# A change to a kernel

A Trainium2 kernel in raw Bass. Each change is traced through the code before it is run; then its result is given, and at the end why.

## The inputs

From the reference program:

~~~python
kernel_name = 'mk_recurrent_d2_jaxref_r8_0c68e0'
~~~

The reference program's inputs, by name, type and shape:

~~~text
L0_attn_x: float32 [16, 256, 128]
L0_attn_W: float32 [512, 128]
L0_attn_b: float32 [512]
L0_attn_ln_w: float32 [128]
L0_attn_ln_b: float32 [128]
L0_ffn_W_in: float32 [21840, 128]
L0_ffn_b_in: float32 [21840]
L0_ffn_W_out: float32 [128, 21840]
L1_attn_Wq: float32 [128, 128]
L1_attn_Wk: float32 [128, 128]
L1_attn_Wv: float32 [128, 128]
L1_attn_conv_q: float32 [128, 4]
L1_attn_conv_k: float32 [128, 4]
L1_attn_conv_v: float32 [128, 4]
L1_attn_Wb: float32 [16, 128]
L1_attn_Wa: float32 [16, 128]
L1_attn_A_log: float32 [16]
L1_attn_dt_bias: float32 [16]
L1_attn_Wg: float32 [128, 128]
L1_attn_norm_w: float32 [8]
L1_attn_Wo: float32 [128, 128]
L1_ffn_wqkv: float32 [2, 128, 1536]
L1_ffn_q_scale: float32 [2, 64]
L1_ffn_k_scale: float32 [2, 64]
L1_ffn_wo: float32 [2, 512, 128]
L1_ffn_ln_g: float32 [2, 128]
L1_ffn_ln_b: float32 [2, 128]
L1_ffn_w1: float32 [2, 128, 682]
L1_ffn_b1: float32 [2, 682]
L1_ffn_w2: float32 [2, 341, 128]
L1_ffn_b2: float32 [2, 128]
~~~

## The kernel

This version passes the check below. Parts that the changes do not touch are left out, as marked.

~~~python
import math
from contextlib import ExitStack
import numpy as np
import concourse.bass as bass
from concourse import mybir
F32 = mybir.dt.float32
BF16 = mybir.dt.bfloat16
U32 = mybir.dt.uint32
I32 = mybir.dt.int32
ALU = mybir.AluOpType
ACT = mybir.ActivationFunctionType
AX = mybir.AxisListType
P = 128
B, T, D = 16, 256, 128
NT = B * T // P
GT = 4
GW = GT * P
NG = NT // GT
SG = GW // T
EPS = 1e-5
TREES, FAN, DEPTH = 4, 4, 5
TOP = 4
TOP_AT = [TREES * FAN * (FAN ** d - 1) // (FAN - 1) for d in range(TOP + 1)]
TOPW = TOP_AT[TOP]
PICK = TREES * FAN
ROW = 2 * FAN * D + FAN
NH, HD = 16, 8
# ... lines 28 to 30 left out
CT, CB = 64, 16
U0, A0, W0, K0, OPW = 0, 32, 48, 80, 112
LAYERS, HEADS, DH, WIN = 2, 8, 64, 64
INNER = HEADS * DH
HID = 341
HCH = [(0, 128), (128, 128), (256, 85)]
HB = 4
MASKED = -1e30
SLOTS = 3
# ... lines 40 to 44 left out
COLS = dict(b0=0, lnw=4, lnb=5, eps6=6, eps5=7, nw=8, lng=9, lnb1=11, b1=13, b2=25)
NCOL = 27
# ... lines 47 to 81 left out
    def __init__(self, ctx, nc, name, per=1):
        self.sem, self.per = ctx.semaphore(name), per
    def after(self, u, k=None):
        return u * self.per + (self.per if k is None else k)
class Chain:
    def __init__(self, ctx, nc, eng, name, per):
        self.sem, self.per, self.eng, self.n = ctx.semaphore(name), per, eng, 0
# ... lines 89 to 119 left out
def flat(ap):
    return ap.rearrange("p a b -> p (a b)")
RSQRT_OPS = 12
def rsqrt(dve, ch, out, v, add, half, bits, a, floor=None):
# ... lines 124 to 133 left out
def layer0_phase(nc, m, scr, a):
    with Phase(nc) as ctx:
        sb = lambda n, s, d=F32: ctx.enter_context(nc.sbuf_tensor(n, s, d))
        ps = lambda n, s, d=F32: ctx.enter_context(nc.psum_tensor(n, s, d))
        st = lambda n, per=1: Step(ctx, nc, n, per)
# ... lines 139 to 151 left out
        rows = {4: m["wide"][:].rearrange("p (s t x) -> p s t x", s=SLOTS, t=TREES), 5: sb("l0_rows5", [P, SLOTS, TREES, ROW])}
        pick = {L: sb(f"l0_pick{L}", [P, 2, PICK]) for L in (4, 5)}
# ... lines 154 to 166 left out
        S = ps("l0_S", [P, GT, 256])
        acc = [ps(f"l0_acc{k}", [P, GT, D]) for k in (0, 1)]
# ... lines 169 to 171 left out
        early, middle, late = ctx.semaphore("early_in"), ctx.semaphore("middle_in"), ctx.semaphore("late_in")
        consts, halved, padded = st("l0_consts"), st("bias_halved"), st("pad_zeroed")
# ... lines 174 to 180 left out
        got = m["got"]
        ctx.used += [g.sem for L in (4, 5) for g in got[L]]
        pick_ready = {L: st(f"pick{L}_ready") for L in (4, 5)}
# ... lines 184 to 190 left out
        acc_read, merged, xn1_ready = st("acc_read"), st("merged"), st("xn1_ready")
        m_turned, m_kept = st("m_turned"), st("m_kept")
# ... lines 193 to 198 stand in the diff
        ids = lambda ap: ap.rearrange("p j d -> p (j d)")
        on = lambda h: 0 <= h < NG
        grp = lambda r, lead: (r + lead) // GT if (r + lead) % GT == 0 and 0 <= (r + lead) // GT < NG else None
        SLICE = {}
        order = []
        for r in range(FIRST, LAST):
            SLICE[r] = []
            for lead, ks in ((4, range(8, 12)), (8, (0,)), (7, (1,)), (6, (2, 3)), (5, range(4, 8))):
# ... lines 207 to 217 left out
        def _(sp):
# ... lines 219 to 235 left out
            def keep_x(h):
                sp.wait_ge(merged.sem, merged.after(h))
                sp.dma_start(scr["x"].rearrange("(n p) d -> p n d", p=P)[:, h * GT:(h + 1) * GT, :], m["x_tok"][:, h * GT:(h + 1) * GT, :]).then_inc(m["x_stored"].sem, 16)
# ... lines 239 to 241 left out
            sp.wait_ge(gate_full.sem, gate_full.after(NG - 1))
            for k in rest:
                sp.dma_start(m[k], a[k]).then_inc(pre_in, 16)
# ... lines 245 to 250 stand in the diff
            for h in range(0, NG, 2):
                sp.wait_ge(z_kept.sem, z_kept.after(h + 1))
                bs = slice(h * SG, (h + 2) * SG)
                for n, x in enumerate("ab"):
                    sp.dma_start(scr[x][bs].rearrange("b h t -> h b t"), zst[n * NH:(n + 1) * NH, bs]).then_inc(z_stored.sem, 16)
            sp.wait_ge(pre_in, 16 * len(rest))
            sp.wait_ge(weights_in, 16 * len(WEIGHTS))
        @block.gpsimd
        def _(pool):
            ch = Chain(ctx, nc, pool, "l0_pool", 0)
            pool.wait_ge(early, 16 * len(EARLY0))
            pool.tensor_copy(pen16[:], w["pen"][:]).then_inc(consts.sem, 1)
            pool.tensor_scalar(halfb[:], m["cols"][:, COLS["b0"]:COLS["b0"] + 4], 0.5, None, ALU.mult).then_inc(halved.sem, 1)
# ... lines 264 to 266 left out
            def gather(L, r):
# ... lines 268 to 273 left out
                if r >= SLOTS:
                    pool.wait_ge(spread[L].sem, spread[L].after(r - SLOTS))
                for p in range(TREES):
                    pool.indirect_dma_start(rows[L][:, r % SLOTS, p, :], None, a[f"table{L}"],
                                            bass.IndirectOffsetOnAxis(ap=at[:, p:p + 1], axis=0)).then_inc(got[L][r % SLOTS].sem, 16)
            def sigmoids(h):
                pool.wait_ge(gate_kept.sem, gate_kept.after(h, 3))
                for z in (gi, gf):
                    pool.tensor_scalar(z[:], z[:], 0.5, 0.5, ALU.mult, ALU.add).then_inc(fi_ready.sem, 1)
            def scale(h):
                pool.wait_ge(n_ready.sem, n_ready.after(h))
                ch.link(pool.tensor_tensor(n_[:], n_[:], wide("lnw0"), ALU.mult))
                pool.tensor_tensor(n_[:], n_[:], wide("lnb0"), ALU.add).then_inc(affine.sem, 1)
# ... lines 287 to 306 left out
        def _(pe):
# ... lines 308 to 332 left out
            def gate(h, n):
# ... lines 334 to 364 left out
            def weigh(h, k):
                n, d = POS[h, k], level_of(k)
                pe.wait_ge(log_kept.sem, n + 1)
                wd = width_of(k)
# ... lines 369 to 390 left out
            def spread_rows(L, r):
                h, j = r // GT, r % GT
                out = acc[h % 2][:, j, :]
                if L == 4:
                    if j == 0 and h >= 2:
                        pe.wait_ge(acc_read.sem, acc_read.after(h - 2))
                    pe.wait_ge(ftop_kept.sem, ftop_kept.after(h))
                    pe.matmul(out, ftop[:, h % 2, j, :], m["ident"][:], start=(j == 0), stop=False, is_transpose=True, skip_group_check=True)
                for k in range(PICK):
# ... lines 400 to 402 left out
                    ins = pe.matmul(out, rows[L][:, r % SLOTS, p, (FAN + f) * D:(FAN + f + 1) * D], m["ident"][:],
                                    start=False, stop=(L == 5 and k == PICK - 1), is_transpose=True, skip_group_check=True)
                ins.then_inc(spread[L].sem, 1)
            def turn_f(h):
                pe.wait_ge(raised.sem, raised.after(h))
# ... lines 408 to 413 stand in the diff
                    pe.wait_ge(log_kept.sem, len(order))
                    pe.wait_ge(ftop_kept.sem, ftop_kept.after(NG - 1))
                    pe.wait_ge(gate_kept.sem, gate_kept.after(NG - 1))
# ... lines 417 to 421 left out
            pe.wait_ge(consts.sem, 1)
            for g in range(NG + 5):
# ... lines 424 to 442 left out
                if on(g - 2):
                    weigh(g - 2, 6)
                    gate(g - 2, 0)
# ... lines 446 to 451 stand in the diff
                    weigh(g - 2, 7)
                    weigh(g - 2, 8)
# ... lines 454 to 508 left out
        def _(act):
# ... lines 510 to 547 left out
            def gelu_top(h, k):
                n = POS[h, k]
                wd = width_of(k)
# ... lines 551 to 661 left out
        def _(dve):
            ch = Chain(ctx, nc, dve, "l0_dve", 0)
            four = lambda ap: ap.rearrange("p (a f) -> p a f", f=FAN)
            def dots(L, r):
# ... lines 666 to 670 left out
                for k in range(PICK):
                    row = rows[L][:, s, k // FAN, :]
                    z, bias = row[:, k % FAN * D:(k % FAN + 1) * D], row[:, 2 * FAN * D + k % FAN:2 * FAN * D + k % FAN + 1]
                    ins = dve.tensor_tensor_reduce(z, z, x, 1.0, bias, ALU.mult, ALU.add, accum_out=pick[L][:, r % 2, k:k + 1])
                ins.then_inc(pick_ready[L].sem, 1)
            def moves(at, tiles, best, hits, ranked, move, read=None):
                cols = tiles * TREES
# ... lines 678 to 739 left out
            def norms(r):
# ... lines 741 to 748 left out
                cols = []
# ... lines 750 to 775 left out
            for g in range(NG + 4):
# ... lines 777 to 803 left out
                if g == NG + 3:
# ... lines 805 to 808 left out
                    choose5(GT * (g - 3) + 2)
                if on(g - 1):
# ... lines 811 to 816 stand in the diff
    with Phase(nc) as ctx:
        sb = lambda n, s, d=F32: ctx.enter_context(nc.sbuf_tensor("pr_" + n, s, d))
        ps = lambda n: ctx.enter_context(nc.psum_tensor("pr_" + n, [P, GW], F32))
        st = lambda n, per=1: Step(ctx, nc, "pr_" + n, per)
        groups = [(c, g) for c in range(T // CT) for g in (0, 1)]
        N, NC = len(groups), CT // 2
        wj = {x: m[f"conv_{x}"] for x in "qkv"}
        stage = {x: sb(f"stage_{x}", [P, 2, B // 2, CT]) for x in "qkv"}
        Y = {x: sb(f"Y{x}", [P, 2, HD, CT]) for x in "qkv"}
        zz, soft = (m["qT"][:, k].rearrange("p (a g) t -> p a g t", a=2) for k in (0, 1))
# ... lines 827 to 829 left out
        sq, ss, lss, lnhd, one_ = sb("sq", [P, 2, CT, HD]), sb("ss", [P, 2, CT]), sb("lss", [P, 2, CT]), sb("lnhd", [P, 1]), sb("one", [P, 2])
# ... lines 831 to 834 left out
        qt, ow = (m["shared"][:, z:z + at2 - at1].rearrange("p (c n i g d) -> p c n i g d", c=2, i=2, n=NC, g=2) for z in (at1, at2))
        bank = [ps(f"ps{k}") for k in range(3)]
        K_ps, q_ps, tw_ps = ps("K"), ps("q"), ps("tw")
        z_ps = [ps(f"z{k}") for k in (0, 1)]
        rt_ps = z_ps[0][:, 0:2 * CT].rearrange("p (k t) -> p k t", k=2)
        th_ps = [z_ps[k][:, c0:c0 + HD * NC].rearrange("p (n d) -> p n d", d=HD) for k, c0 in ((1, 0), (0, 128))]
        mm_ps, L_ps = z_ps[1][:, 256:256 + CT + NC], z_ps[1][:, 384:384 + NC]
        mi_ps, m21_ps = mm_ps[:, 0:CT], mm_ps[:, CT:]
        projected, silued = st("projected", 3), st("silued", 3)
# ... lines 844 to 850 stand in the diff
        late, kept = st("late_weights", 16), m["ops_stored"]
        abs_ready, e_ready, log_ready, part_ready, neg_exp, neg_ready = (st(k) for k in ("abs_ready", "e_ready", "log_ready", "part_ready", "neg_exp", "neg_ready"))
        sp_ready, al_ready, be_ready, gates_ready = st("sp_ready"), st("al_ready"), st("be_ready"), st("gates_ready")
        squared, ss_ready, logged, rooted, lnhd_set = st("squared"), st("ss_ready"), st("ss_logged"), st("rooted"), st("lnhd_set")
        K_kept, A_kept, m_kept = st("K_kept"), st("A_kept"), st("m_kept")
        K_ready, Q_ready, W_ready, L_ready, U_ready, m_ready = (st(k + "_ready") for k in ("K", "Q", "W", "L", "U", "m"))
        dve_done, pool_done = st("dve_done"), st("pool_done")
        gate_buf = [m[x].rearrange("p a k t -> p (a k t)")[:, k * GW:(k + 1) * GW] for x in ("qT", "kT") for k in range(4)]
# ... lines 859 to 866 left out
        one = lambda ap: ap.unsqueeze(2).broadcast_to([P, NC, HD])
        @block.sync
        def _(sp):
            sp.wait_ge(z_stored.sem, z_stored.after(0))
            for k, x in enumerate("ab"):
                for g in (0, 1):
                    sp.dma_start(zz[:, k, g, :], scr[x][8 * g:8 * g + 8].rearrange("b h t -> (b h) t")).then_inc(z_in.sem, 16)
            def put(n, k):
                x = "qkv"[k]
                sp.wait_ge(silued.sem, silued.after(n, k + 1))
                sp.dma_start(scr[x][n].rearrange("b r t -> r b t"), stage[x][:, n % 2]).then_inc(y_stored[x].sem, 16)
            def get(n, k):
                x = "qkv"[k]
                sp.wait_ge(y_stored[x].sem, y_stored[x].after(n))
                if n >= 2:
                    if x == "v":
                        sp.wait_ge(W_ready.sem, W_ready.after(n - 2))
# ... lines 884 to 896 stand in the diff
                    put(j // 3, j % 3)
                if j:
# ... lines 899 to 903 left out
                if j in (14, 20):
                    keep((j - 14) // 6)
            keep(T // CT - 2)
            sp.wait_ge(kept[0].sem, kept[0].after(0))
            for v in (0, 1):
                src = m["xT_pad"][:, v, TAPS - 1:]
                sp.dma_start(m["hT"][0:64, v, :], src[0:64, :]).then_inc(m["hT_in"][v].sem, 16)
                sp.dma_start(m["hT"][64:P, v, 1:T], src[64:P, 0:T - 1]).then_inc(m["hT_in"][v].sem, 16)
                load_chunk(sp, m, scr, v)
            def keep_gate(g):
                sp.wait_ge(gate_silued.sem, gate_silued.after(g))
# ... lines 915 to 923 stand in the diff
            for n, (c, g) in enumerate(groups):
                for k, x in enumerate("qkv"):
                    if n:
                        pe.wait_ge(silued.sem, silued.after(n - 1, k + 1))
                    for j in range(TAPS):
                        ins = pe.matmul(bank[k][:], wj[x][:, j, :], m["xT_pad"][:, 8 * g:8 * g + 8, c * CT + j:(c + 1) * CT + j],
                                        start=(j == 0), stop=(j == TAPS - 1))
                    ins.then_inc(projected.sem, 1)
            for g in range(NG):
                if g < 3:
                    pe.wait_ge(silued.sem, silued.after(N - 1, g + 1))
# ... lines 935 to 949 stand in the diff
                x = "qkv"[k]
                act.wait_ge(projected.sem, projected.after(n, k + 1))
                if n >= 2:
                    act.wait_ge(y_stored[x].sem, y_stored[x].after(n - 2))
                act.activation(stage[x][:, n % 2], bank[k][:].rearrange("p (b t) -> p b t", t=CT), ACT.Silu).then_inc(silued.sem, 1)
            def squares(n):
                if n:
                    act.wait_ge(ss_ready.sem, ss_ready.after(n - 1))
                for k, x in enumerate("kq"):
# ... lines 959 to 961 left out
            def roots(n):
                act.preload_act_table_set("natural_log_exp_and_others")
                act.wait_ge(ss_ready.sem, ss_ready.after(n))
                act.activation(lss[:], ss[:], ACT.Ln, bias=m["cols"][:, COLS["eps6"]:COLS["eps6"] + 1]).then_inc(logged.sem, 1)
# ... lines 966 to 969 left out
                act.activation(rt_ps[:, 1, :], lss[:, 1, :], ACT.Exp, scale=-0.5, bias=lnhd[:]).then_inc(rooted.sem, 1)
            def keep_K(n):
                c, g = groups[n]
                if c >= 2 and g == 0:
                    act.wait_ge(kept[c % 2].sem, kept[c % 2].after(c // 2 - 1))
# ... lines 975 to 977 left out
            def keep_m(n):
                if n >= 2:
                    act.wait_ge(pool_done.sem, pool_done.after(n - 2))
                act.wait_ge(m_ready.sem, m_ready.after(n))
                act.copy(mm[:, n % 2, :], mm_ps).then_inc(m_kept.sem, 1)
# ... lines 983 to 988 stand in the diff
            act.activation(soft[:, 0], zz[:, 0], ACT.Abs, bias=m["dt_compact"][:, 0:1])
# ... lines 990 to 993 left out
            act.wait_ge(lnhd_set.sem, 1)
            act.activation(u, soft[:, 0], ACT.Ln, bias=one_[:, 1:2])
            act.activation(soft[:, 1], soft[:, 1], ACT.Ln, bias=one_[:, 0:1]).then_inc(log_ready.sem, 1)
# ... lines 997 to 1010 left out
            for n in range(N):
# ... lines 1012 to 1022 left out
                keep_m(n)
                if n + 1 < N:
# ... lines 1025 to 1036 stand in the diff
                if n == N - 3:
                    pool.wait_ge(late.sem, 16 * len(m["late"]))
                    pool.tensor_copy(m["ident16"][:], m["ident"][:])
                    pool.tensor_copy(m["mask16"][:].rearrange("p j w k c -> p (j w) k c"), m["mask"][:].rearrange("p j w c -> p (j w) c").unsqueeze(2).broadcast_to([P, 4, HEADS // 2, P]))
                t = t2[:].rearrange("p (n d) -> p n d", d=HD)
                pool.wait_ge(y_in["v"][n % 2].sem, y_in["v"][n % 2].after(n // 2))
                if c >= 2 and g == 0:
                    pool.wait_ge(kept[c % 2].sem, kept[c % 2].after(c // 2 - 1))
# ... lines 1045 to 1057 left out
                pool.tensor_tensor(o[:, :, 1, :], o[:, :, 1, :], t, ALU.add).then_inc(pool_done.sem, 1)
                pool.wait_ge(pool_done.sem, pool_done.after(n))
        @block.vector
        def _(dve):
            ch = Chain(ctx, nc, dve, "pr_dve", 0)
            link = ch.link
            def sums(n):
# ... lines 1065 to 1067 left out
                dve.tensor_reduce(ss[:], sq[:], AX.X, ALU.add).then_inc(ss_ready.sem, 1)
# ... lines 1069 to 1093 left out
            for n, (c, g) in enumerate(groups):
# ... lines 1095 to 1100 left out
                        dve.tensor_tensor(m["tab"][:, L_].rearrange("p a c t j -> p (a c) t j"), m["rot"][:].rearrange("p a c t j -> p (a c) t j"),
                                          m["qk_scale"][:, L_].rearrange("p a c j -> p (a c) j").unsqueeze(2).broadcast_to([P, 4, 2, DH]), ALU.mult)
# ... lines 1103 to 1106 left out
                if n >= 2:
                    dve.wait_ge(pool_done.sem, pool_done.after(n - 2))
# ... lines 1109 to 1122 left out
                if c >= 2 and g == 0:
                    dve.wait_ge(kept[c % 2].sem, kept[c % 2].after(c // 2 - 1))
# ... lines 1125 to 1134 left out
                ch.wait(n8)
                nA = ch.mark(dve.tensor_tensor(q, q, tw, ALU.subtract))
# ... lines 1137 to 1147 stand in the diff
    sp.dma_start(m["de_ops"][:, c % 2].rearrange("p n x -> p (n x)"), scr["ops"][c]).then_inc(m["ops_in"][c % 2].sem, 16)
    sp.dma_start(m["de_qo"][:, c % 2].rearrange("p k n i x -> p k (n i x)"), scr["qo"][c * CB // CT][:, :, r:r + n * 4 * HD]).then_inc(m["qo_in"][c % 2].sem, 16)
def local_phase(nc, m, scr, out):
    U = LAYERS * B
    with Phase(nc) as ctx:
        sb = lambda n, s, d=F32: ctx.enter_context(nc.sbuf_tensor("lo_" + n, s, d))
        ps = lambda n: ctx.enter_context(nc.psum_tensor("lo_" + n, [P, 512], F32))
        st = lambda n, per=1: Step(ctx, nc, "lo_" + n, per)
        NP = HEADS // 2
        hT = m["hT"]
        sq = sb("sq", [P, 2, 2 * INNER])
# ... lines 1159 to 1161 left out
        c1, c2 = sb("c1", [P, 2, 2 * INNER]), sb("c2", [P, 2 * INNER])
        V, VE = sb("V", [P, 3, 2, INNER]), sb("VE", [P, 2, INNER])
        qT, kT = m["qT"], m["kT"]
# ... lines 1165 to 1175 left out
        ops, qo = m["de_ops"], m["de_qo"]
        S = sb("de_S", [P, NR, 2 * HD * HD])
# ... lines 1178 to 1183 left out
        qk_ps = ctx.enter_context(nc.psum_tensor("lo_qk_ps", [P, 2, INNER], F32))
        q_ps, k_ps = qk_ps[:, 0, :], qk_ps[:, 1, :]
        v_ps, ft_ps, o_ps, h_ps = (ps(n) for n in ("v_ps", "ft_ps", "o_ps", "h_ps"))
        s_ps = ctx.enter_context(nc.psum_tensor("lo_s_ps", [P, 2, NP * P], F32))
        consts = st("consts")
        hT_in, VE_in = m["hT_in"], [st(f"VE_in{z}", 32) for z in (0, 1)]
        qk_full, v_full, sq_ready, v_kept, parts = st("qk_full", 2), st("v_full", 2), st("sq_ready", 2), st("v_kept", 2), st("rot_parts", 2)
        rn_ready, rot_ready = st("rn_ready"), st("rot_ready", 2)
        f2_full, q_kept, k_kept = st("qk_turned", 4), st("q_kept", 2), st("k_kept", 2)
        crossed, rotated = st("qk_crossed", 2), st("qk_rotated", 2)
# ... lines 1194 to 1200 left out
        ctx.used.append(m["gate_stored"].sem)
        ctx.used += [s.sem for n in ("hT_in", "ops_in", "qo_in", "ops_stored") for s in m[n]]
# ... lines 1203 to 1208 stand in the diff
        h_of = lambda w: s_ps[:, 0, :] if w == LAST else h_ps[:]
        y1_of = lambda w: y1s[w == LAST]
        ft_of = lambda x: s_ps[:, 1, 0:T] if x == LAST - 1 else ft_ps[:, 0:T]
        MIX = [(0, 0), (0, 1), (0, 2), (0, 3), (1, 0), (1, 1), (1, 3), (1, 2)]
        line = lambda ap, pat: ap.rearrange(f"{pat} -> p ({pat[2:]})")
        sq_l, c1_l, qT_l, kT_l = line(sq[:], "p a x"), line(c1[:], "p a x"), line(qT, "p a k t"), line(kT, "p a k t")
# ... lines 1215 to 1221 left out
        y_last, x_last = (z.rearrange("p (h s d) -> p h s d", h=2, d=D) for z in (sq_l[:, 0:2 * GW], c2[:]))
# ... lines 1223 to 1225 left out
        y_ready, ends, y_stored = st("y_ready"), st("last_product"), st("y_stored", 16)
        last_ready = st("last_ready")
# ... lines 1228 to 1230 left out
        on = lambda u: 0 <= u < U
        @block.sync
        def _(sp):
# ... lines 1234 to 1239 left out
            def shift(u):
                if u >= B:
                    sp.wait_ge(y2_ready.sem, y2_ready.after(u - B))
# ... lines 1243 to 1245 left out
                sp.dma_start(hT[0:64, u % 2, :], src[0:64, :]).then_inc(hT_in[u % 2].sem, 16)
                sp.dma_start(hT[64:P, u % 2, 1:T], src[64:P, 0:T - 1]).then_inc(hT_in[u % 2].sem, 16)
# ... lines 1248 to 1261 left out
            rows = lambda ap: ap.rearrange("(n p) d -> p n d", p=P)
            def load_o(n):
                sp.dma_start(by_tile(u_buf(n)), seqs("o", n)).then_inc(parts_in[n].sem, 16)
            def load_gate(n):
                sp.dma_start(by_tile(g_buf(n)), seqs("gate", n)).then_inc(parts_in[n].sem, 16)
            def load_x(n):
                sp.dma_start(by_tile(x_buf(n)), rows(scr["x"])[:, tiles(n), :]).then_inc(x_in[n].sem, 16)
            for t in range(1, U):
# ... lines 1270 to 1274 left out
                if t == U - 3:
                    sp.wait_ge(y1_ready.sem, y1_ready.after(B + 7))
# ... lines 1277 to 1281 left out
            sp.wait_ge(y1_ready.sem, y1_ready.after(B + 13))
# ... lines 1283 to 1285 left out
            sp.wait_ge(m["gate_stored"].sem, m["gate_stored"].after(NG - 1))
            for n in range(4):
                load_gate(n)
            sp.wait_ge(parts.sem, parts.after(LAST))
# ... lines 1290 to 1301 left out
                load_o(n)
            for k, n in enumerate((0, 1, 4, 5, 2)):
# ... lines 1304 to 1327 stand in the diff
                if i == 0 and u >= 3:
                    pe.wait_ge(u_ready.sem, u_ready.after(u - 3, 2))
                pe.matmul(v_ps[:], hT[:, u % 2, at], m["wqkv"][:, u // B, 2 * INNER:], start=True, stop=True).then_inc(v_full.sem, 1)
            def turn_qk(v, i, w):
                if w:
                    pe.wait_ge(rot_ready.sem, rot_ready.after(v, i + 1))
                else:
                    pe.wait_ge(parts.sem, parts.after(v, i + 1))
# ... lines 1336 to 1348 left out
                for k in range(NP):
                    out, at = dst[:, k * P:(k + 1) * P], slice(w * INNER + k * P, w * INNER + (k + 1) * P)
                    ins = pe.transpose(out, c1[:, i, at], m["ident"][:])
                ins.then_inc(f2_full.sem, 1)
            def scores(v, j):
# ... lines 1354 to 1359 stand in the diff
                    pe.wait_ge(pn_ready.sem, 2 * (2 * v + j))
                s_ps = s_of(v, j)
                for e in (0, 1):
                    r = slice(64 * e, 64 * e + 64)
                    for w in (0, 1):
                        pe.matmul(s_ps[64 * w:64 * w + 64, e, :], m["ident16"][r, r], flat(m["mask16"][r, j, w]), start=True, stop=False, skip_group_check=True)
# ... lines 1366 to 1379 left out
            def turn_prob(v, j, e):
                pe.wait_ge(pn_ready.sem, pn_ready.after(v, 2 * j + e + 1))
                dst = prob_bank(v, 2 * j + e)
                if (j, e) == (0, 0):
                    pe.wait_ge(k_kept.sem, k_kept.after(v))
                    if v - 2 >= B:
                        pe.wait_ge(t_kept.sem, t_kept.after(v - 2 - B))
# ... lines 1387 to 1416 left out
            def out_proj(w):
# ... lines 1418 to 1420 left out
                    pe.wait_ge(y2_ready.sem, y2_ready.after(w - 1))
                for k in range(NP):
# ... lines 1423 to 1428 stand in the diff
            def variance(w):
                pe.wait_ge(sqx_ready.sem, sqx_ready.after(w))
                pe.matmul(h_of(w)[:, T:2 * T], m["mean_mat"][:], sqx[:], start=True, stop=True).then_inc(var_full.sem, 1)
            def hidden(w, k):
                at, n = HCH[k]
# ... lines 1434 to 1571 left out
        def _(act):
            ch = Chain(ctx, nc, act, "lo_act", 1)
            def squares(u, i):
                n = 2 * u + i
# ... lines 1576 to 1582 stand in the diff
                if u >= 3:
                    act.wait_ge(pv_full.sem, pv_full.after(u - 3))
# ... lines 1585 to 1597 left out
            def keep_pT(v, j, e):
# ... lines 1599 to 1601 left out
                act.copy(flat(pT[:, j, e, :, :]), prob_bank(v, 2 * j + e)).then_inc(pt_kept.sem, 1)
# ... lines 1603 to 1607 left out
            def square_c(w):
# ... lines 1609 to 1611 left out
                act.activation(sqx[:], h_of(w)[:, 0:T], ACT.Square).then_inc(sqx_ready.sem, 1)
# ... lines 1613 to 1620 left out
            def keep_k(v, i):
# ... lines 1622 to 1624 left out
                act.copy(kT[:, v % 2, :, i * P:(i + 1) * P], qk_bank(2 * i + 1)[:].rearrange("p (k t) -> p k t", t=P)).then_inc(k_kept.sem, 1)
# ... lines 1626 to 1628 left out
                    act.wait_ge(m["gate_stored"].sem, m["gate_stored"].after(NG - 1))
# ... lines 1630 to 1646 left out
                act.activation(gg[0:n, k, :], src[0:n, T:2 * T], ACT.Gelu, bias=m["b1"][0:n, c:c + 1]).then_inc(gg_ready.sem, 1)
# ... lines 1648 to 1748 left out
            silu_out(LAST - 1)
            silu_out(LAST)
# ... lines 1751 to 1759 stand in the diff
            pool.wait_ge(consts.sem, 1)
            link = chd.link
            by_key = lambda n, at, c: ops[:, n // NR % 2, n % NR, at:at + 16 * c].rearrange("p (i g k) -> p i g k", g=2, k=HD).unsqueeze(3).broadcast_to([P, c, 2, HD, HD])
            def recur(n):
# ... lines 1764 to 1767 left out
                both = now.rearrange("p (g v k) -> p g v k", g=2, k=HD).unsqueeze(1).broadcast_to([P, 3, 2, HD, HD])
# ... lines 1769 to 1779 left out
                pool.tensor_tensor(new, part[:], kS[:, 2].rearrange("p g v k -> p (g v k)"), ALU.add).then_inc(S_ready.sem, 1)
                pool.wait_ge(S_ready.sem, S_ready.after(n))
            def scale_k(u, i):
                pool.wait_ge(parts.sem, parts.after(u, i + 1))
                pool.wait_ge(rn_ready.sem, rn_ready.after(u))
                z = c1[:, i, INNER:].rearrange("p (h j) -> p h j", j=DH)
                pool.tensor_tensor(z, z, rn[:, u % 2, i, HEADS:].unsqueeze(2).broadcast_to([P, HEADS, DH]), ALU.mult).then_inc(rot_ready.sem, 1)
# ... lines 1787 to 1806 left out
        def _(dve):
# ... lines 1808 to 1818 left out
            def answer(h, part):
                p, n0 = h // 2 % 2, HB * (h % 2)
                o = o_[:, h % 2]
                if part == 0:
                    dve.tensor_reduce(o.rearrange("p n i x -> p (n i x)"), qS[:].rearrange("p (a k) -> p a k", k=HD), AX.X, ALU.add).then_inc(o_summed.sem, 1)
                    return
                dve.wait_ge(o_summed.sem, o_summed.after(h))
                dve.tensor_tensor(o, o, qo[:, p, 1, n0:n0 + HB], ALU.add).then_inc(o_ready.sem, 1)
# ... lines 1827 to 1830 left out
                dve.tensor_reduce(oss[:], osq[:].rearrange("p n i (g v) -> p (n i g) v", v=HD), AX.X, ALU.add).then_inc(oss_ready.sem, 1)
# ... lines 1832 to 1840 left out
            def sums_of(u, i):
                n = 2 * u + i
                dve.wait_ge(sq_ready.sem, n + 1)
                if i == 0 and u:
                    dve.wait_ge(ss_floored.sem, ss_floored.after(u - 1))
                ins = dve.tensor_reduce(ss[:, i, :], sq[:, i, :].rearrange("p (h j) -> p h j", j=DH), AX.X, ALU.add)
# ... lines 1847 to 1849 left out
            def floors(u):
                if u:
# ... lines 1852 to 1862 stand in the diff
                dve.tensor_tensor(turned_heads[:, :, :, 0:H2], heads[:, :, :, H2:DH], rot(u, i, 1, 0, H2), ALU.mult)
# ... lines 1864 to 1875 stand in the diff
                if v:
                    dve.wait_ge(prob_ready.sem, prob_ready.after(v - 1, 2 * j + 2))
                chm.link(dve.tensor_reduce(flat(nmx[:, j]), s_of(v, j)[:].rearrange("p e (k t) -> p (e k) t", t=P), AX.X, ALU.max, negate=True))
                dve.tensor_tensor(nmx[:, j], nmx[:, j], rn[:, v % 2, j, 0:HEADS].rearrange("p (k e) -> p e k", e=2), ALU.mult).then_inc(mx_ready.sem, 1)
            def normalise(v, j):
                if v == 0 and j == 0:
                    for k in (0, 1):
                        dve.wait_ge(m["ops_stored"][k].sem, m["ops_stored"][k].after(T // CT // 2 - 1))
# ... lines 1884 to 1894 left out
            def residual(w):
                dve.wait_ge(wo_full.sem, wo_full.after(w))
                dve.tensor_tensor(y1_of(w)[:, 1:T + 1], yin(w), h_of(w)[:, 0:T], ALU.add).then_inc(y1_ready.sem, 1)
            def normed(w):
# ... lines 1899 to 1901 left out
                dve.scalar_tensor_tensor(hn[:], h_of(w)[:, 0:T], col("lng", w // B), rstd[:], ALU.mult, ALU.mult).then_inc(hn_ready.sem, 1)
            def gate(w, k):
# ... lines 1904 to 1907 left out
                dve.scalar_tensor_tensor(gg[0:n, k, :], src[0:n, 0:T], m["b1"][0:n, c:c + 1], gg[0:n, k, :], ALU.add, ALU.mult).then_inc(u_ready.sem, 1)
            def output(x):
                dve.wait_ge(w2_full.sem, w2_full.after(x))
                if x > B:
                    dve.wait_ge(t_full.sem, t_full.after(x - 1 - B))
                dst = yT[:, x, :] if x < B else y2[:]
                dve.scalar_tensor_tensor(dst, h_of(x)[:, 0:T], col("b2", x // B), y1_of(x)[:, 1:T + 1], ALU.add, ALU.add).then_inc(y2_ready.sem, 1)
# ... lines 1915 to 1920 left out
            def multiply(n):
                dve.wait_ge(mixed.sem, mixed.after(n))
                dve.wait_ge(silued.sem, silued.after(MIX[n][1]))
                dve.tensor_tensor(by_tile(u_buf(n)), by_tile(mix_ps[n]), m["xn_tok"][:, tiles(n), :], ALU.mult).then_inc(product.sem, 1)
            def add_x(n):
                dve.wait_ge(product.sem, product.after(2))
                dve.wait_ge(x_in[n].sem, 16)
                dve.tensor_tensor(u_buf(n), u_buf(n), x_buf(n), ALU.add).then_inc(last_ready.sem, 1)
# ... lines 1929 to 1933 left out
            def add_last(s0, s1, k):
                dve.wait_ge(ends.sem, k)
                for n in (3, 6):
                    dve.wait_ge(x_in[n].sem, 16)
                dve.tensor_tensor(y_last[:, :, s0:s1, :], y_last[:, :, s0:s1, :], x_last[:, :, s0:s1, :], ALU.add).then_inc(last_ready.sem, 1)
# ... lines 1939 to 2004 left out
            multiply(4)
            blend(7)
            gate(LAST, 0)
            gate(LAST, 1)
# ... lines 2009 to 2026 stand in the diff
        m2["de_qo"] = ctx.enter_context(nc.sbuf_tensor("lo_de_qo", [P, 2, 2, CB // 2, 2, 2 * HD], F32))
        m2["shared"] = ctx.enter_context(nc.sbuf_tensor("prepared_then_rounds", [P, 2 * (CT // 2) * (OPW + 8 * HD)], F32))
        m2["mask16"] = ctx.enter_context(nc.sbuf_tensor("mask16", [P, 2, 2, HEADS // 2, P], BF16))
        with ExitStack() as c:
            m3 = dict(m2)
            for k in ONCE2:
                m3[k] = c.enter_context(nc.sbuf_tensor(k, SHAPES2[k], F32, side="left" if k == "rot" else "right"))
            m3["late"] = list(ONCE2)
            prepare_phase(nc, m3, scr, a)
# ... lines 2036 to 2042 left out
def lay_out(v):
# ... lines 2044 to 2052 left out
    at = [(FAN ** d - 1) // (FAN - 1) for d in range(DEPTH + 2)]
# ... lines 2054 to 2064 left out
    bias = np.concatenate([lv(b_in, d).reshape(-1) for d in range(TOP)])[place]
# ... lines 2066 to 2068 left out
    for k in range(12):
# ... lines 2070 to 2072 left out
        parts = [hits[z], top_out[z]] if d == 2 else [top_out[z], hits[z]]
# ... lines 2074 to 2084 left out
    b1 = v["L1_ffn_b1"]
    cols = [feature_cols(v["L0_attn_b"], 4), v["L0_attn_ln_w"][:, None], v["L0_attn_ln_b"][:, None],
# ... lines 2087 to 2115 left out
    rot = np.stack([np.stack([8 * cos * scale, 8 * sin * scale]), np.stack([cos / scale, sin / scale])])
# ... lines 2117 to 2129 left out
SHAPES0 = dict(
    cols=[P, NCOL], ident=[P, P], pen=[P, P], top_in=[P, TOPW], top_out=[P, 12, D + PICK], top_bias=[P, 12],
    W0T=[P, 4 * P], lnw0=[P, D], lnb0=[P, D], iota=[P, FAN ** (TOP - 1)], iota1=[P, PICK], first=[P, PICK],
    base4=[P, GT * TREES], base5=[P, TREES])
SHAPES1 = dict(
# ... lines 2135 to 2138 left out
SHAPES2 = dict(
    wqkv=[P, LAYERS, 3 * INNER], wo=[P, LAYERS, INNER // P, D], w1=[P, LAYERS, 2 * HID],
    w2=[P, LAYERS, len(HCH), D], qk_scale=[P, LAYERS, 2, 2, DH], rot=[P, 2, 2, 2, DH],
    mask=[P, 2, 2, P], center=[P, 2, P], mean_mat=[P, P],
# ... lines 2143 to 2149 stand in the diff
def program(nc, a, out):
    tok = lambda ap: ap.rearrange("(n p) d -> p n d", p=P)
    with ExitStack() as keep:
        res = lambda k, s: keep.enter_context(nc.sbuf_tensor(k, s, F32))
        m = {k: res(k, s) for k, s in dict(cols=[P, NCOL], ident=[P, P], xn_tok=[P, NT, D], xT_pad=[P, B, PADT], pre=[P, PRE]).items()}
        at = 0
# ... lines 2156 to 2160 left out
        at = 0
# ... lines 2162 to 2178 left out
        scr = {k: nc.dram_tensor("scratch_" + k, s, F32, kind="Internal").ap() for k, s in SCRATCH.items()}
# ... lines 2180 to 2191 left out
~~~

## The check

Each version is built for the chip and then run in the instruction-level simulator with its race detector on. The run must end, and the outputs must be finite and agree with the reference within bounds. A version can fail by a data race, a semaphore race, a deadlock, NaN or inf, wrong values, a read of memory that it has not written, or a refusal by the build. The simulator fills memory that was never written with NaN and refuses most reads of bytes that still belong to an earlier tile.

## Change 1, to the kernel above

~~~diff
--- before.py
+++ after.py
@@ -193,6 +193,7 @@
         z_full, z_kept, z_stored = st("z_full"), st("z_kept"), m["z_stored"]
         pre_early, pre_in, weights_in = ctx.semaphore("pre_early_in"), ctx.semaphore("pre_in"), ctx.semaphore("weights_in")
         scaling, scaled_rows = st("norm_scaling"), st("norm_rows")
+        multiplied = st("bias_multiplied")
         norm_rounds = [r for r in range(NG + 4) if 0 <= r < NG or 0 <= r - 4 < NG]
         block = ctx.block()
         FIRST, LAST = -10, NT + 4
@@ -245,6 +246,7 @@
             for h in range(3, NG - 1):
                 keep_x(h)
             sp.wait_ge(spread[4].sem, spread[4].after(NT - 1))
+            sp.wait_ge(got[5][(NT - 1) % SLOTS].sem, got[5][(NT - 1) % SLOTS].after((NT - 1) // SLOTS))
             for k in WEIGHTS:
                 sp.dma_start(m[k], a[k]).then_inc(weights_in, 16)
             keep_x(NG - 1)
@@ -408,6 +410,16 @@
                 for j in range(GT):
                     ins = pe.transpose(acc[h % 2][:, j, :], t_[:, j, :], m["ident"][:])
                 ins.then_inc(f_turned.sem, 1)
+            def bias():
+                pe.wait_ge(weights_in, 16 * len(WEIGHTS))
+                pe.wait_ge(acc_read.sem, acc_read.after(NG - 2))
+                for L_ in range(LAYERS):
+                    for side in (0, 1):
+                        for k, (at, wd) in enumerate(HCH):
+                            c, n = COLS["lnb1"] + L_, 6 * L_ + 3 * side + k
+                            ins = pe.matmul(acc[NG % 2][0:wd, 0, n:n + 1], m["w1"][:, L_, side * HID + at:side * HID + at + wd],
+                                            m["cols"][:, c:c + 1], start=True, stop=True)
+                ins.then_inc(multiplied.sem, 1)
             def z(h):
                 if h == 0:
                     pe.wait_ge(pre_early, 16 * len(PRE_EARLY))
@@ -446,6 +458,8 @@
                     penalty(g - 2, 9)
                 for h in range(NZ, NG - 1) if g == NG + 4 else ():
                     z(h)
+                if g == NG + 4:
+                    bias()
                 if on(g - 5):
                     turn_m(g - 5)
                 if on(g - 2):
@@ -811,6 +825,11 @@
                     choose(g - 1, 1)
                 if on(g) or on(g - 4):
                     norms(g)
+            dve.wait_ge(multiplied.sem, 1)
+            for wd, ks in ((P, (0, 1)), (HCH[2][1], (2,))):
+                chunks = lambda ap: ap.rearrange("p (a k) -> p a k", k=3)[0:wd, :, ks[0]:ks[-1] + 1]
+                dve.tensor_tensor(chunks(m["b1"]), chunks(acc[NG % 2][:, 0, 0:6 * LAYERS]),
+                                  chunks(m["cols"][:, COLS["b1"]:COLS["b1"] + 6 * LAYERS]), ALU.add)
 def sized(ap):
     return ap.rearrange("p a d -> p (a d)")
 def prepare_phase(nc, m, scr, a):
@@ -844,7 +863,6 @@
         z_stored, z_in = m["z_stored"], st("z_in", 64)
         x_stored = m["x_stored"]
         ctx.used += [z_stored.sem, x_stored.sem]
-        multiplied = st("bias_multiplied")
         gated, gate_silued, gate_stored = st("gated"), st("gate_silued"), m["gate_stored"]
         y_stored = {x: st("stored_" + x, 16) for x in "qkv"}
         y_in = {x: [st(f"in_{x}{k}", 16) for k in (0, 1)] for x in "qkv"}
@@ -884,13 +902,13 @@
                     else:
                         sp.wait_ge(Q_ready.sem, Q_ready.after(n - 2))
                 sp.dma_start(Y[x][:, n % 2].rearrange("p d t -> p (d t)"), scr[x][n].rearrange("b (h d) t -> (b h) (d t)", d=HD)).then_inc(y_in[x][n % 2].sem, 16)
-            def keep(c):
+            def keep(c, both=True):
                 sp.wait_ge(dve_done.sem, dve_done.after(2 * c + 1))
                 sp.wait_ge(A_kept.sem, A_kept.after(2 * c + 1))
                 sp.wait_ge(pool_done.sem, pool_done.after(2 * c + 1))
                 rows = scr["ops"][c * CT // CB:(c + 1) * CT // CB].rearrange("s p x -> p s x")
                 sp.dma_start(rows, ops[:, c % 2].rearrange("p (s n) x -> p s (n x)", n=CB // 2)).then_inc(kept[c % 2].sem, 16)
-                for k, z in enumerate((qt, ow)):
+                for k, z in enumerate((qt, ow) if both else (qt,)):
                     sp.dma_start(scr["qo"][c, :, k], z[:, c % 2].rearrange("p n i g d -> p (n i g d)")).then_inc(kept[c % 2].sem, 16)
             for j in range(3 * N + 1):
                 if j < 3 * N:
@@ -915,9 +933,7 @@
                 sp.dma_start(scr["gate"][2 * g:2 * g + 2].rearrange("b r t -> r b t"), gate_buf[g].rearrange("p (b t) -> p b t", t=T)).then_inc(gate_stored.sem, 16)
             for g in range(NG - 2):
                 keep_gate(g)
-            keep(T // CT - 1)
-            for g in range(NG - 2, NG):
-                keep_gate(g)
+            keep(T // CT - 1, False)
             sp.wait_ge(late.sem, 16 * len(m["late"]))
         @block.tensor
         def _(pe):
@@ -935,15 +951,6 @@
                 else:
                     pe.wait_ge(gate_silued.sem, gate_silued.after(g - 3))
                 pe.matmul(bank[g % 3][:], m["WgT"][:], m["xT_pad"][:, g * SG:(g + 1) * SG, TAPS - 1:], start=True, stop=True).then_inc(gated.sem, 1)
-            pe.wait_ge(gate_silued.sem, gate_silued.after(6))
-            for L_ in range(LAYERS):
-                for side in (0, 1):
-                    for k, (at, wd) in enumerate(HCH):
-                        s = COLS["lnb1"] + L_
-                        n = 6 * L_ + 3 * side + k
-                        ins = pe.matmul(bank[0][0:wd, n:n + 1], m["w1"][:, L_, side * HID + at:side * HID + at + wd],
-                                        m["cols"][:, s:s + 1], start=True, stop=True)
-            ins.then_inc(multiplied.sem, 1)
         @block.scalar
         def _(act):
             def silu(n, k):
@@ -983,6 +990,12 @@
             def silu_gate(g):
                 act.wait_ge(gated.sem, gated.after(g))
                 act.activation(gate_buf[g], bank[g % 3][:], ACT.Silu).then_inc(gate_silued.sem, 1)
+            def keep_gate(g):
+                act.wait_ge(gate_silued.sem, gate_silued.after(g))
+                act.dma_start(scr["gate"][2 * g:2 * g + 2].rearrange("b r t -> r b t"), gate_buf[g].rearrange("p (b t) -> p b t", t=T)).then_inc(gate_stored.sem, 16)
+            def keep_answers(c):
+                act.wait_ge(pool_done.sem, pool_done.after(2 * c + 1))
+                act.dma_start(scr["qo"][c, :, 1], ow[:, c % 2].rearrange("p n i g d -> p (n i g d)")).then_inc(kept[c % 2].sem, 16)
             act.preload_act_table_set("natural_log_exp_and_others")
             act.activation(neg[:, 0:1], m["dt_compact"][:, 1:2], ACT.Exp).then_inc(neg_exp.sem, 1)
             act.wait_ge(z_in.sem, z_in.after(0))
@@ -1025,12 +1038,18 @@
                     roots(n + 1)
                 for k in {N - 3: (0, 1, 2), N - 1: (6, 7)}.get(n, ()):
                     silu_gate(k)
+            for g in range(NG - 2, NG):
+                keep_gate(g)
+            keep_answers(T // CT - 1)
         @block.gpsimd
         def _(pool):
             ch = Chain(ctx, nc, pool, "pr_pool", 0)
             pool.memset(one_[:, 0:1], 1.0)
             pool.memset(one_[:, 1:2], 2.0)
             pool.memset(lnhd[:], -0.5 * math.log(HD)).then_inc(lnhd_set.sem, 1)
+            pool.wait_ge(lnhd_set.sem, 1)
+            pool.memset(m["hT"][64:P, :, 0:1], 0.0).then_inc(lnhd_set.sem, 1)
+            pool.wait_ge(lnhd_set.sem, 2)
             pool.wait_ge(gates_ready.sem, 1)
             for n, (c, g) in enumerate(groups):
                 w, U, o = field(W0, c, g), field(U0, c, g), part_of(ow, c, g)
@@ -1137,11 +1156,6 @@
                 ch.wait(nA)
                 dve.tensor_tensor(q[:, :, 1, :], q[:, :, 1, :], th_ps[0], ALU.subtract).then_inc(dve_done.sem, 1)
                 dve.wait_ge(dve_done.sem, dve_done.after(n))
-            dve.wait_ge(multiplied.sem, 1)
-            for wd, ks in ((P, (0, 1)), (HCH[2][1], (2,))):
-                pick = lambda ap: ap.rearrange("p (a k) -> p a k", k=3)[0:wd, :, ks[0]:ks[-1] + 1]
-                dve.tensor_tensor(pick(m["b1"][:]), pick(bank[0][:, 0:6 * LAYERS]),
-                                  pick(m["cols"][:, COLS["b1"]:COLS["b1"] + 6 * LAYERS]), ALU.add)
 def load_chunk(sp, m, scr, c):
     n = CB // 2
     r = (c * n % (CT // 2)) * 4 * HD
@@ -1203,6 +1217,7 @@
         S_ready, qS_read, o_ready, oss_ready, orms_ready, o_normed = (st("de_" + k) for k in ("S_ready", "qS_read", "o_ready", "oss_ready", "orms_ready", "o_normed"))
         olog_ready, o_summed = st("de_olog_ready"), st("de_o_summed")
         LAST = U - 1
+        qk_of = lambda u, i: s_ps if (u, i) == (0, 1) else qk_ps
         qk_bank = lambda k: o_ps if k == 2 else ft_ps
         prob_bank = lambda v, k: s_ps[:, k - 2, :] if v == LAST and k >= 2 else (ft_ps, ft_ps, h_ps, o_ps)[k][:]
         s_of = lambda v, j: qk_ps if (v, j) == (LAST, 1) else s_ps
@@ -1304,24 +1319,24 @@
                 sp.wait_ge(y_ready.sem, y_ready.after(k))
                 sp.dma_start(rows(out)[:, tiles(n), :], by_tile(u_buf(n))).then_inc(y_stored.sem, 16)
             sp.wait_ge(last_ready.sem, last_ready.after(0))
+            sp.dma_start(rows(out)[:, NT - 2:NT, :], y_last[:, :, 3, :]).then_inc(y_stored.sem, 16)
+            sp.wait_ge(last_ready.sem, last_ready.after(1))
+            for h in (0, 1):
+                sp.dma_start(rows(out)[:, NT - 8 + h:NT - 2:2, :], y_last[:, h, 0:3, :]).then_inc(y_stored.sem, 16)
+            sp.wait_ge(last_ready.sem, last_ready.after(2))
             sp.dma_start(rows(out)[:, tiles(7), :], by_tile(u_buf(7))).then_inc(y_stored.sem, 16)
-            for k, s0, s1 in ((1, 0, 3), (2, 3, 4)):
-                sp.wait_ge(last_ready.sem, last_ready.after(k))
-                for h in (0, 1):
-                    sp.dma_start(rows(out)[:, NT - 8 + 2 * s0 + h:NT - 8 + 2 * s1:2, :], y_last[:, h, s0:s1, :]).then_inc(y_stored.sem, 16)
-            sp.wait_ge(y_stored.sem, y_stored.after(9))
+            sp.wait_ge(y_stored.sem, y_stored.after(8))
         @block.tensor
         def _(pe):
-            pe.wait_ge(consts.sem, 1)
             def project(u, i):
                 if i == 0:
                     pe.wait_ge(hT_in[u % 2].sem, hT_in[u % 2].after(u // 2))
                 n = 2 * u + i
-                if n:
-                    pe.wait_ge(parts.sem, n)
+                if n >= 2:
+                    pe.wait_ge(parts.sem, n if n > 2 else 1)
                 at = slice(i * P, (i + 1) * P)
                 for k in (0, 1):
-                    ins = pe.matmul(qk_ps[:, k, :], hT[:, u % 2, at], m["wqkv"][:, u // B, k * INNER:(k + 1) * INNER], start=True, stop=True)
+                    ins = pe.matmul(qk_of(u, i)[:, k, :], hT[:, u % 2, at], m["wqkv"][:, u // B, k * INNER:(k + 1) * INNER], start=True, stop=True)
                 ins.then_inc(qk_full.sem, 1)
                 if n:
                     pe.wait_ge(v_kept.sem, n)
@@ -1354,6 +1369,8 @@
                 par = v % 2
                 pe.wait_ge(q_kept.sem, q_kept.after(v, j + 1))
                 pe.wait_ge(k_kept.sem, k_kept.after(v, j + 1))
+                if (v, j) == (0, 0):
+                    pe.wait_ge(parts.sem, parts.after(0))
                 if (v, j) == (LAST, 1):
                     pe.wait_ge(parts.sem, parts.after(LAST))
                 elif 2 * v + j:
@@ -1423,6 +1440,8 @@
                     ins = pe.matmul(h_of(w)[:, 0:T], m["wo"][:, w // B, k, :], oT[:, w % 2, k, :], start=(k == 0), stop=(k == NP - 1))
                 ins.then_inc(wo_full.sem, 1)
             def center(w):
+                if w == 0:
+                    pe.wait_ge(consts.sem, 1)
                 pe.wait_ge(y1_ready.sem, y1_ready.after(w))
                 pe.matmul(h_of(w)[:, 0:T], m["center"][:, 0, :], y1_of(w)[:, 1:T + 1], start=True, stop=False)
                 pe.matmul(h_of(w)[:, 0:T], m["center"][:, 1, :], y1_of(w)[:, 0:T], start=False, stop=True).then_inc(xc_full.sem, 1)
@@ -1576,7 +1595,7 @@
                 act.wait_ge(qk_full.sem, n + 1)
                 if n >= 2:
                     act.wait_ge(parts.sem, n - 1)
-                act.activation(sq[:, i, :], flat(qk_ps[:]), ACT.Square).then_inc(sq_ready.sem, 1)
+                act.activation(sq[:, i, :], flat(qk_of(u, i)[:]), ACT.Square).then_inc(sq_ready.sem, 1)
             def keep_v(u, i):
                 n = 2 * u + i
                 act.wait_ge(v_full.sem, n + 1)
@@ -1751,9 +1770,6 @@
         @block.gpsimd
         def _(pool):
             chd = Chain(ctx, nc, pool, "de_pool", 0)
-            cleared = st("pool_cleared")
-            pool.memset(hT[64:P, :, 0:1], 0.0).then_inc(cleared.sem, 1)
-            pool.wait_ge(cleared.sem, 1)
             pool.memset(S[:, 0], 0.0)
             pool.memset(y1s[1][:, 0:1], 0.0)
             pool.memset(y1s[0][:, 0:1], 0.0).then_inc(consts.sem, 1)
@@ -1852,11 +1868,11 @@
                     dve.wait_ge(ss_logged.sem, ss_logged.after(u - 1))
                 dve.tensor_scalar(ssf[:], ss[:].rearrange("p a h -> p (a h)"), 1e-24, None, ALU.max).then_inc(ss_floored.sem, 1)
             H2 = DH // 2
-            heads = qk_ps[:].rearrange("p a (h j) -> p a h j", j=DH)
+            heads_of = lambda u, i: qk_of(u, i)[:].rearrange("p a (h j) -> p a h j", j=DH)
             turned_heads = c2[:].rearrange("p (a h j) -> p a h j", a=2, j=DH)
             rot = lambda u, i, c, j0, j1: m["tab"][:, u // B, :, c, i, j0:j1].unsqueeze(2).broadcast_to([P, 2, HEADS, j1 - j0])
             def cross(u, i):
-                n = 2 * u + i
+                n, heads = 2 * u + i, heads_of(u, i)
                 dve.wait_ge(sq_ready.sem, n + 1)
                 if n:
                     dve.wait_ge(parts.sem, n)
@@ -1864,12 +1880,12 @@
                 dve.tensor_tensor(turned_heads[:, :, :, H2:DH], heads[:, :, :, 0:H2], rot(u, i, 1, H2, DH), ALU.mult).then_inc(crossed.sem, 1)
             def along(u, i):
                 dve.wait_ge(crossed.sem, crossed.after(u, i + 1))
-                dve.tensor_tensor(heads, heads, rot(u, i, 0, 0, DH), ALU.mult).then_inc(rotated.sem, 1)
+                dve.tensor_tensor(heads_of(u, i), heads_of(u, i), rot(u, i, 0, 0, DH), ALU.mult).then_inc(rotated.sem, 1)
             def add_parts(u, i):
                 dve.wait_ge(rotated.sem, rotated.after(u, i + 1))
                 if u:
                     dve.wait_ge(f2_full.sem, f2_full.after(u - 1, 2 * i + 2))
-                dve.tensor_tensor(c1[:, i, :], flat(qk_ps[:]), c2[:], ALU.add).then_inc(parts.sem, 1)
+                dve.tensor_tensor(c1[:, i, :], flat(qk_of(u, i)[:]), c2[:], ALU.add).then_inc(parts.sem, 1)
             def maxima(v, j):
                 dve.wait_ge(s_full.sem, s_full.after(v, j + 1))
                 dve.wait_ge(rn_ready.sem, rn_ready.after(v))
@@ -2009,18 +2025,17 @@
             gate(LAST, 2)
             multiply(5)
             output(LAST)
-            multiply(7)
-            add_x(7)
             multiply_last(0, 3, 4)
-            add_last(0, 3, 1)
             multiply_last(3, 4, 5)
             add_last(3, 4, 2)
+            multiply(7)
+            add_last(0, 3, 2)
+            add_x(7)
 def layer1(nc, m, x_scope, scr, a, out):
     with ExitStack() as ctx:
         m2 = dict(m)
         x_scope.close()
         m2["tab"] = m["tab"].rearrange("p (l a c t j) -> p l a c t j", l=LAYERS, a=2, c=2, t=2)
-        m2["b1"] = ctx.enter_context(nc.sbuf_tensor("b1_local", [P, 6 * LAYERS], F32))
         m2["ident16"] = ctx.enter_context(nc.sbuf_tensor("ident16", [P, P], BF16))
         m2["hT"] = ctx.enter_context(nc.sbuf_tensor("lo_hT", [P, 2, T], F32))
         m2["de_ops"] = ctx.enter_context(nc.sbuf_tensor("lo_de_ops", [P, 2, CB // 2, OPW], F32))
@@ -2143,7 +2158,7 @@
     WgT=[P, P], WoT=[P, P])
 ONCE2 = ("qk_scale", "rot", "mask")
 WEIGHTS = [k for k in SHAPES2 if k not in ONCE2]
-WIDE = dict({k: SHAPES2[k] for k in WEIGHTS}, qT=[P, 2, HEADS // 2, T], kT=[P, 2, HEADS // 2, T], tab=[P, LAYERS * 2 * 2 * 2 * DH])
+WIDE = dict({k: SHAPES2[k] for k in WEIGHTS}, qT=[P, 2, HEADS // 2, T], kT=[P, 2, HEADS // 2, T], tab=[P, LAYERS * 2 * 2 * 2 * DH], b1=[P, 6 * LAYERS])
 SCRATCH = dict(
     q=[2 * T // CT, B // 2, P, CT], k=[2 * T // CT, B // 2, P, CT], v=[2 * T // CT, B // 2, P, CT], a=[B, NH, T], b=[B, NH, T],
     ops=[T // CB, P, CB // 2 * OPW], qo=[T // CT, P, 2, CT // 2 * 4 * HD], o=[B, P, T], gate=[B, P, T], x=[B * T, D])
~~~

### Trace

1. Hunks in order.
- Layer 0 gains the step `multiplied`.
- SP waits on `got[5]` before loading `WEIGHTS`.
- PE gains `bias()`, which writes `acc[0]` columns 0..11 and runs once at `g == NG + 4`.
- DVE ends layer 0 by writing `m["b1"]`.
- The prepare phase loses `multiplied` and its PE and DVE bias blocks.
- `keep` gains `both`; SP stores gates 0..5, ACT stores gates 6 and 7 and the last `ow`.
- Pool's `hT` memset moves from the local phase to prepare, with `lnhd_set` counting to 2.
- Local: `qk_of` puts tile (0,1) in `s_ps`; the waits in `project`, `scores` and `center` change; the heads become functions of (u,i).
- The tail reorders DVE work and output stores; the final count becomes `after(8)`.
- `b1_local` goes; `b1` joins `WIDE`.

2. Does `b1` fit in the wide area? `rows[4]` views `m["wide"]` as 3·4·1028 = 12336 words. `WIDE` holds wqkv 3072, wo 1024, w1 1364, w2 768, center 256, mean_mat 128, WgT and WoT 256, qT 2048, kT 2048 and tab 1024, which is 11988. Adding 12 gives 12000, below 12336. The placement code is left out, but `sp.dma_start(m[k], a[k])` shows these views existing in layer 0, and two-dimensional use matches `m["tab"].rearrange("p (l ...`.

3. The words 11988..11999 lie in slot 2, tree 3 of `rows[4]` (start 11308, offset 680), which PE reads for r = 2, 5, ..., 29. Can DVE overwrite them early? DVE waits `multiplied`; PE reaches that after `weights_in` is full; SP issues those loads after `spread[4].after(NT - 1)`. All table-4 rows have been consumed. Closed.

4. `bias` operands. NT = 32 and NG = 8, so `acc[NG % 2]` is `acc[0]`, one bank of 512 fp32 words. `w1` arrives by DMA, and `16 * len(WEIGHTS)` is the full count, which the DMA page requires for landed data. `cols` columns 11 and 12 were loaded early. Twelve single-matmul groups with `start=True` clear bits, not data, as the Trainium skill's PSUM page says, so earlier columns survive. Rows 0:85 are written for k = 2, and DVE reads exactly 85 there; k = 0, 1 are read on 128.

5. Is `acc[0]` free? Group 6 is its last tree user, since group 7 uses `acc[1]`. `bias` waits `acc_read.after(NG - 2)`, the same guard that `spread_rows` takes before overwriting a bank two groups later. The body that increments `acc_read` is left out. `turn_f(6)` writes `acc[0]` too, but on the same PE queue, and a later group's reuse would need its reader finished under that very guard. After `bias`, `turn_m(7)` follows; its destination is left out. If it follows the `h % 2` convention it is `acc[1]`. Nothing printed collides with DVE's read.

6. Can the PE wait at g = 12 deadlock? Before `WEIGHTS`, SP needs `merged` up to group 6, `spread[4]` for row 31, and the new `got[5][31 % 3 = 1].after(10)`. Slot 1 serves r = 1, 4, ..., 31, eleven uses, so u = 10 is the last. That gather needs `spread[5]` of row 28 and the row-31 choice, issued by DVE around g = 10. `keep_x(7)` stays after the loads, so `merged(7)` is not in the path. `turn_m(6)` was at g = 11. DVE waits `multiplied` only after its loop. No cycle appears.

7. DVE's bias addition takes one PSUM input, one SBUF input and an SBUF output, all starting at partition 0: legal. The two writes touch disjoint columns; the readers are two phases later. In prepare, the only wait tied to the removed blocks was DVE's on `multiplied`, and it goes too. `bank[0]` then has no later reader there.

8. `keep(3, False)` posts ops and qt, 32; ACT's `keep_answers(3)` posts 16; together 48, as three stores did. `kept[1]` therefore ends at 96, which `normalise` awaits for both. Could ACT's store meet the earlier wait for 48? It is issued after all of n = 7, while the c = 3 waits are before that, and `keep(1)` alone supplies 48. Dropping `dve_done` for `ow` asks who writes `ow`: Pool takes `part_of(ow, c, g)` and ends with `pool_done`. The middle of Pool's body is left out, but the last addition into `o` carries that increment.

9. Gates 6 and 7: `silu_gate` for both runs at n = N−1, before ACT's `keep_gate`, which waits `gate_silued` for completion. `gate_stored` still totals 8·16, and local waits use `after(NG - 1)`, the full count, so mixed queues do not matter.

10. `lnhd_set`: Pool waits for 1 before issuing the second increment, so ACT's wait for 1 is met only by the intended one. `m["hT"]` is set in `m2` before `m3 = dict(m2)`; column 0 of partitions 64:128 is disjoint from the DMA's `1:T`. Local shifts also write `1:T`, so the zero survives.

11. Moving PE's `consts` wait: `consts` now guards only `S` and column 0 of `y1s`. PE first reads `y1_of(w)[:, 0:T]` in `center`, and w = 0 waits there. Closed.

12. `project` by hand. n = 0 writes `qk_ps`; n = 1 writes `s_ps` with no parts wait, the first use of these banks in this phase; n = 2 rewrites `qk_ps` after parts ≥ 1, which is (0,0)'s `add_parts`, its last reader; n = 3 waits for 3, the middle trip n = 20 for 20, the last n = 63 for 63. ACT's square for n = 1 reads `s_ps` while DVE works n = 0 in `qk_ps`: different banks. `cross(0,1)` waits `sq_ready` 2 and parts 1, so `c2` and the bank are quiet. `along` and `add_parts` use the same `qk_of`, shape [P, 2, 512] in both tensors.

13. Who takes `s_ps` next? `scores(0,0)` writes it; the added `parts.after(0)` equals 2, covering `add_parts(0,1)`. ACT's square is covered through `cross`. The other users, `h_of(LAST)`, `ft_of(LAST-1)` and `prob_bank` for LAST, come far later.

14. Tail. `last_ready` now counts `add_last(3,4)`, `add_last(0,3)`, `add_x(7)`, and SP stores in that order. `y_last[:, :, 3, :]` goes to tiles 30, 31; h rows go to 24+h, 26+h, 28+h; tile group 7 is last. Stores: 5+1+2+1 = 9, so `after(8)` = 144. `add_x(7)` waits `product.after(2)`, three products; the printed calls are n = 4, 5, 7, so 7 is the third. Both `add_last` wait `ends` ≥ 2, covering both `multiply_last`.

15. Does delaying `multiply(7)` starve PE? `multiply_last` waits inside left-out lines, and so does any PE wait on `product`. A PE reuse of mix bank 7 before the last products would make a cycle; no printed line shows one. It stays the open point.

16. Weighing: no fault was found in the printed lines. The riskiest new access is `bias` writing `acc[0]` and reading `w1`, closed by `pe.wait_ge(acc_read.sem, acc_read.after(NG - 2))` and the `weights_in` wait; next is `s_ps` for (0,1), closed by `parts.after(0)`. The residual risk is the unseen tail order and the unseen `turn_m` bank. The forecast is a pass.

Verdict before the run: it passes the check (chance of passing: 80 in 100).

### Result

The version passed the check. It also gave the right result on a Trainium2 chip.

## Why change 1 passed

A near version failed with a data race:

~~~text
RaceCondition: Serialization hazard (Pool instruction with Q7 core 4 writing SBUF partitions 64-79 then Pool instruction with Q7 core 0 writing SBUF partitions 64-79): the earlier instruction is Pool instruction #299 and engine Pool is only synchronized with Pool instructions through #296 when the current instruction issues; two Q7 cores both reading, or both writing, the same 16 SBUF partitions at the same time can corrupt data and hang the Pool engine (seen on trn2 hardware). Make the Pool engine wait for the earlier instruction's completion before it issues the current one.
Earlier instruction:
[cut]
~~~

From that version to this one:

~~~diff
--- before.py
+++ after.py
@@ -1048,5 +1048,7 @@
             pool.memset(one_[:, 1:2], 2.0)
             pool.memset(lnhd[:], -0.5 * math.log(HD)).then_inc(lnhd_set.sem, 1)
-            pool.memset(m["hT"][64:P, :, 0:1], 0.0)
+            pool.wait_ge(lnhd_set.sem, 1)
+            pool.memset(m["hT"][64:P, :, 0:1], 0.0).then_inc(lnhd_set.sem, 1)
+            pool.wait_ge(lnhd_set.sem, 2)
             pool.wait_ge(gates_ready.sem, 1)
             for n, (c, g) in enumerate(groups):
~~~

The riskiest spot is Pool's moved clear `pool.memset(m["hT"][64:P, :, 0:1], 0.0)`. The memsets of `one_` and `lnhd` before it are printed without partition slices; `one_` and `lnhd` have 128 partitions, so their core 4 writes partitions 64-79. An operand starting at 64 has its cores counted from there, so core 0 writes 64-79. Program order does not separate the cores: the Trainium skill's GPSIMD page says consecutive Pool instructions are no barrier between them.

`pool.wait_ge(lnhd_set.sem, 1)` before the clear makes Pool wait until the `lnhd` memset has finished on all cores. The near version lacked it, and the message names that clash: core 4, then core 0, both writing 64-79, with Pool synchronized only through #296 while the earlier one is #299. Which of the three full-width memsets is #299 the message leaves uncertain; likely one of them, and the clear is likely the later instruction. The second wait, for 2, holds later Pool work behind the clear; no run with only one of the two waits is shown.

The deciding rule is the message's serialization hazard. In the kernel before the change the clear stood first among the local Pool block's memsets, with `pool.wait_ge(cleared.sem, 1)` after it; what `Phase` puts before it is left out.

The trace in hindsight. The forecast was right. Steps 5, 8, 12 and 13 close real risks, but step 10, on the decisive lines, argues only semaphore counting, that `m["hT"]` exists in `m3`, and column overlap; it never sees that the two waits separate Q7 cores.

Step 7 is false: "the only wait tied to the removed blocks was DVE's on `multiplied`". The removed PE block also held `pe.wait_ge(gate_silued.sem, gate_silued.after(6))`, so two waits went.

The other numbers recount: 11988 and 12336 words, 48 and 96, nine stores and 144. Step 3's word range, the `acc_read` producer in step 5, the timing in step 6, the product count in step 14 and step 15 rest on left-out lines. The pass settles the open tail order and the `turn_m` bank for this check.

To carry over. When a Pool memset on a partition slice such as `[64:P]` is moved beside full-width Pool instructions, check for a completion wait both before and after it, since its Q7 cores are counted from the slice's start.
